# A change to a kernel

A Trainium2 kernel in raw Bass. Each change is traced through the code before it is run; then its result is given, and at the end why.

## The inputs

From the reference program:

~~~python
kernel_name = 'mk_xattn_ffn_d1_seqx_r8_d83af4'
~~~

The reference program's inputs, by name, type and shape:

~~~text
x: float32 [64, 64, 256]
ctx_2048: float32 [64, 64, 256]
mask_BxS2_ik0: int32 [64, 64]
L0_xattn_Wq: float32 [256, 256]
L0_xattn_bq: float32 [256]
L0_xattn_Wk: float32 [256, 256]
L0_xattn_bk: float32 [256]
L0_xattn_Wv: float32 [256, 256]
L0_xattn_bv: float32 [256]
L0_xattn_Wo: float32 [256, 256]
L0_xattn_bo: float32 [256]
L0_xattn_ln_gamma: float32 [256]
L0_xattn_ln_beta: float32 [256]
L0_xattn_residual_scale: float32 []
L0_ffn_norm_w: float32 [256]
L0_ffn_w_gv: float32 [2048, 256]
L0_ffn_w_out: float32 [256, 1024]
~~~

## The kernel

This version passes the check below. Parts that the changes do not touch are left out, as marked.

~~~python
from contextlib import ExitStack
import numpy as np
import concourse.bass as bass
from concourse import mybir
ALU = mybir.AluOpType
ACT = mybir.ActivationFunctionType
AX = mybir.AxisListType
F32 = mybir.dt.float32
BF16 = mybir.dt.bfloat16
F32R = mybir.dt.float32r
I32 = mybir.dt.int32
I16 = mybir.dt.int16
P = 128
BATCH, SEQ, D = 64, 64, 256
HEADS, HD = 16, 16
HIDDEN = 1024
TOKENS = BATCH * SEQ
GROUP = 512
TILES = GROUP // P
KC = D // P
# ... lines 21 to 23 left out
ROWS = HPC // SLOTS
BLOCK = P // ROWS
VS = HD + 1
HALVES = 2
LEAD = TILES // 2
# ... lines 29 to 37 left out
def nth(k, per_group, i):
    return k * per_group + i + 1
def first_group(k):
    return isinstance(k, int) and k == 0
# ... lines 42 to 53 left out
def cols(k):
    return slice(tiles(k)[0] * P, (last(k) + 1) * P)
# ... lines 56 to 59 left out
def build_program(nc, x, ctxT, maskT, slots, wqT, wkT, wvT, woT, bqc, bkc, bvc, bo, gamma, beta, rscale,
                  norm_w, wgvT, woutT, ident, out):
    stack = ExitStack()
    with stack:
        def sb(name, shape, dtype=F32):
            return stack.enter_context(nc.sbuf_tensor(name, shape, dtype))
        def sem(name):
            return stack.enter_context(nc.semaphore(name))
        w_q, w_k, w_v, w_o = (sb(n, [P, KC, D]) for n in ("w_q", "w_k", "w_v", "w_o"))
        w_q2, w_k2, w_v2 = ([sb(f"{n}_{part}", [P, KC, D], F32R) for part in ("high", "low")] for n in ("w_q", "w_k", "w_v"))
        w_gv8 = sb("w_gv8", [P, KC, 2 * HIDDEN], BF16)
        w_out8 = sb("w_out8", [P, HC, D], BF16)
        wraw = sb("wraw", [P, KC, 2 * HIDDEN])
        wraw2 = sb("wraw2", [P, HC, D])
        eye = sb("eye", [P, P])
        eye16 = sb("eye16", [P, P], BF16)
# ... lines 76 to 104 left out
        ctx_t = sb("ctx_t", [P, KC, GROUP])
        xhT = sb("xhT", [P, KC, GROUP])
        ctx_2 = [sb(f"ctx_{part}", [P, KC, GROUP], F32R) for part in ("high", "low")]
# ... lines 108 to 113 stand in the diff
        zr = sb("zr", [P, TILES, 2 * HPC])
        av = sb("av", [P, TILES, 2 * HPC, HD])
        avT = sb("avT", [P, TILES, KC, P])
# ... lines 117 to 150 left out
        y_end = sb("y_end", [P, LEAD, D])
        bank = [stack.enter_context(nc.psum_tensor(f"bank{i}", [P, GROUP], F32)) for i in range(3)]
        gv_ps = stack.enter_context(nc.psum_tensor("gv_ps", [P, 2, HIDDEN // GROUP, GROUP], F32))
        ffn_ps = stack.enter_context(nc.psum_tensor("ffn_ps", [P, GROUP], F32))
        gv_bank = [gv_ps[:, r // 2, r % 2, :] for r in range(ROWS)]
# ... lines 156 to 161 stand in the diff
            sem(n) for n in ("loaded_eye", "loaded_bias", "loaded_mask", "loaded_out", "loaded_norm"))
# ... lines 163 to 168 stand in the diff
        pool_set, vbd_set, eye16_ready = sem("pool_set"), sem("vbd_set"), sem("eye16_ready")
        stats1_done, mv1_done, ve1_done, rstd1_done = (sem(n) for n in ("stats1_done", "mv1_done", "ve1_done", "rstd1_done"))
        norm1_ready, xh_ready, xT_ready, xT_copied = sem("norm1_ready"), sem("xh_ready"), sem("xT_ready"), sem("xT_copied")
        w_split, ctx_high, ctx_split, x_high, x_split = (sem(n) for n in ("w_split", "ctx_high", "ctx_split", "x_high", "x_split"))
        w_high = sem("w_high")
        q_ready, q_copied = sem("q_ready"), sem("q_copied")
        k_ready, k_copied = sem("k_ready"), sem("k_copied")
        v_ready, v_copied = sem("v_ready"), sem("v_copied")
        scores_ready, exp_done, top_ready, probs_ready = (sem(n) for n in ("scores_ready", "exp_done", "top_ready", "probs_ready"))
        last_probs_ready = sem("last_probs_ready")
        weighed, zr_ready, av_ready = sem("weighed"), sem("zr_ready"), sem("av_ready")
        avT_ready, avT_copied = sem("avT_ready"), sem("avT_copied")
        o_ready, d_ready, stats2_done, mv2_done = (sem(n) for n in ("o_ready", "d_ready", "stats2_done", "mv2_done"))
        ve2_done, rstd2_ready, dg_ready, x1_ready = (sem(n) for n in ("ve2_done", "rstd2_ready", "dg_ready", "x1_ready"))
        xb_ready, stats3_done, mv3_done = sem("xb_ready"), sem("stats3_done"), sem("mv3_done")
        vm3_done, sq3_done, root3_done, cs_ready, norm3_ready = (
            sem(n) for n in ("vm3_done", "sq3_done", "root3_done", "cs_ready", "norm3_ready"))
        z_ready, zmax_ready, zd_done, zq_done, cg_ready = (sem(n) for n in ("z_ready", "zmax_ready", "zd_done", "zq_done", "cg_ready"))
        z8_ready, z8T_ready, z8T_copied = (sem(n) for n in ("z8_ready", "z8T_ready", "z8T_copied"))
        res_scale_done, res_scale_ready, res_ready = sem("res_scale_done"), sem("res_scale_ready"), sem("res_ready")
        gate_ready, value_ready, silu_ready, h_ready = (sem(n) for n in ("gate_ready", "value_ready", "silu_ready", "h_ready"))
        hmax_ready, hm_done, hq_done, h8_ready = (sem(n) for n in ("hmax_ready", "hm_done", "hq_done", "h8_ready"))
        h8T_ready, h8T_copied, y_ps_ready, y_ready = (sem(n) for n in ("h8T_ready", "h8T_copied", "y_ps_ready", "y_ready"))
        hd_ready, bounds_ready, means_ready, table_ready = (sem(n) for n in ("hd_ready", "bounds_ready", "means_ready", "table_ready"))
        rs_ready = sem("rs_ready")
        stored = sem("stored")
        stood_dve, stood_pool, stood_pe = sem("stood_dve"), sem("stood_pool"), sem("stood_pe")
# ... lines 196 to 204 left out
        def edge(k):
            return isinstance(k, int) and k in (0, LAST)
        def x_rows(k):
            return x_e[k // LAST] if edge(k) else x_m[k - 1]
        def ctx_cols(k, c):
# ... lines 210 to 218 stand in the diff
            step(LAST - 1, True, True, False)
            finish()
# ... lines 221 to 226 stand in the diff
                sp.dma_start(x_t[:, span(k), :], x_rows(k)).then_inc(x_loaded, 16)
            def load_xb(k):
# ... lines 229 to 235 stand in the diff
            sp.sem_inc(stored, 16 * LEAD)
            wgv_v = wgvT.rearrange("(c p) n -> p c n", p=P)
            load_x(0)
# ... lines 239 to 248 stand in the diff
            sp.dma_start(wraw[:, 1, :], wgv_v[:, 1, :]).then_inc(loaded_wffn[1], 16)
# ... lines 250 to 257 stand in the diff
            sp.wait_ge(x1_ready, nth(0, TILES, TILES - 1))
            load_xb(1)
            sp.wait_ge(xh_ready, nth(2, TILES, TILES - 1))
            load_x(3)
            for f in range(LAST + 1):
                k = f + 1
                if k < LAST:
                    sp.wait_ge(ctx_split, nth(k, KC, 1))
                    load_ctx(k + 1)
                for t in tiles(f):
                    if t == 2 and k + 3 <= LAST:
                        sp.wait_ge(xh_ready, nth(k + 2, TILES, TILES - 1))
                        load_x(k + 3)
                    if t == 2 and k < LAST:
                        sp.wait_ge(x1_ready, nth(k, TILES, TILES - 1))
                        load_xb(k + 1)
                    store(f, t)
            sp.wait_ge(stored, 16 * (TOKENS // P + LEAD))
        @block.gpsimd
        def _(pool):
# ... lines 278 to 280 left out
            def ahead_norm(k):
# ... lines 282 to 290 left out
            def x_norm(k):
# ... lines 292 to 297 left out
            def tops(k):
                if not first_group(k):
                    pool.wait_ge(probs_ready, nth(k - 1, 3, 2))
                    pool.wait_ge(last_probs_ready, nth(k - 1, 2, 1))
                stand()
                nc.gpsimd.tensor_copy(top[:, :], top_all[:, bass.ds(k * TILES, TILES)]).then_inc(top_ready, 1)
            def clip_last(k):
# ... lines 305 to 307 left out
                    stand()
                    p = probs[:, TILES - 1, 2 * i:2 * i + 2, :]
                    ts(p, p, top[:, TILES - 1:TILES], EXP_LOW, ALU.min, ALU.max).then_inc(last_probs_ready, 1)
# ... lines 311 to 317 stand in the diff
                    low_part(nc.gpsimd, xhT, xhT_2, c, k, x_split)
            def residual(k):
                pool.wait_ge(xb_loaded, 16 * (k + 1))
                stand()
                for t in tiles(k):
                    ins = tt(xb[:, t, :], xb[:, t, :], beta_b[:, :], ALU.add)
                ins.then_inc(xb_ready, 1)
            def out_norm(k, j):
# ... lines 326 to 329 left out
                pool.wait_ge(ve2_done, nth(k, HALVES, j))
                tt(rstd2[:, n], ve2[:, n], c_root[:, 0, n], ALU.pow).then_inc(rstd2_ready, 1)
            def feed_norm(k, j):
# ... lines 333 to 335 left out
                pool.wait_ge(vm3_done, nth(k, HALVES, j))
                tt(sq3[:, :, n], vm3[:, :, n], c_add[:, :, :], ALU.add).then_inc(sq3_done, 1)
                pool.wait_ge(sq3_done, nth(k, HALVES, j))
                tt(root3[:, :, n], sq3[:, :, n], c_root[:, :, n], ALU.pow).then_inc(root3_done, 1)
                pool.wait_ge(root3_done, nth(k, HALVES, j))
                if first_group(k):
                    pool.wait_ge(means_ready, 1)
                tt(z_sd[:, n], root3[:, 1, n], sq3[:, 1, n], ALU.mult).then_inc(norm3_ready, 1)
                tt(cs[:, n], root3[:, 1, n], c_gv[:, n], ALU.mult).then_inc(cs_ready, 1)
            def feed_scales(k, j):
                n = pair(j)
                pool.wait_ge(cs_ready, nth(k, HALVES, j))
# ... lines 348 to 351 left out
            def residual_scales(k, j):
                n = pair(j)
                tt(one_r1[:, n], root3[:, 0, n], ones[:, n], ALU.add).then_inc(res_scale_done, 1)
                tt(m_r1[:, n], root3[:, 0, n], mv3[:, n, 0], ALU.mult).then_inc(res_scale_done, 1)
                pool.wait_ge(res_scale_done, nth(k, 2 * HALVES, 2 * j + 1))
                tt(neg_m_r1[:, n], m_r1[:, n], c_neg[:, n], ALU.mult).then_inc(res_scale_ready, 1)
            def out_base(k, t):
                pool.wait_ge(res_scale_ready, nth(k, HALVES, t // 2))
                if not first_group(k):
                    pool.wait_ge(y_ready, nth(k - 1, TILES, t))
                stand()
                ts(res_t[:, t, :], x1[:, t, :], one_r1[:, t:t + 1], neg_m_r1[:, t:t + 1], ALU.mult, ALU.add).then_inc(res_ready, 1)
# ... lines 364 to 384 left out
            def step(k, attend, ahead, far):
# ... lines 386 to 413 left out
                if attend:
                    if len(halves(k)) > 1:
                        feed_norm(k, 1)
                    if 0 in halves(k):
                        feed_scales(k, 0)
                    for j in halves(k):
                        residual_scales(k, j)
            def first_step():
                split_x(1)
                pool.wait_ge(loaded_norm, 16 * 4)
# ... lines 424 to 437 stand in the diff
                            (gate_ready, LEAD), (value_ready, LEAD), (h8T_ready, LEAD), (y_ps_ready, LEAD)):
                pe.sem_inc(done, n)
            def output_bias():
                pe.wait_ge(loaded_out, 48)
                pe.wait_ge(bvrep_ready, 1)
                for c in range(KC):
                    mm = nc.tensor.matmul(ffn_ps[:, 0:D], bv_rep[:, c, :], w_o[:, c, :], start=c == 0, stop=c == KC - 1)
                mm.then_inc(wobv_ready, 1)
            def weight_sums(parts):
                pe.wait_ge(wsum_ready, parts[-1] + 1)
                if 0 in parts:
                    pe.wait_ge(bo_ready, 1)
                at = D + (0 not in parts)
                for c in parts:
                    mm = nc.tensor.matmul(ffn_ps[:, at:at + 1], ones[:, :], wsum[:, c:c + 1], start=c == parts[0], stop=c == parts[-1])
                mm.then_inc(wtot_ready, 1)
            def x_turn(k, c, where=None):
                if where is None:
# ... lines 456 to 465 stand in the diff
                    mm = nc.tensor.transpose(where[:, t * P:(t + 1) * P], xh[:, t, c * P:(c + 1) * P], eye[:, :])
                mm.then_inc(xT_ready, 1)
            def three_passes(where, still, moving, split=None):
                passes = [(i, a, b) for a, b in ((0, 0), (1, 0), (0, 1)) for i in range(KC)]
                for n, (i, a, b) in enumerate(passes):
                    if split is not None and b == 1:
                        pe.wait_ge(split, i + 1)
                    mm = nc.tensor.matmul(where, still(a, i), moving(b, i), start=n == 0, stop=n == len(passes) - 1)
# ... lines 474 to 480 stand in the diff
                else:
                    pe.wait_ge(x_split, nth(k, KC, 1))
                if where is None:
                    where = bank[Q_BANK[c]]
                    if c == 0:
# ... lines 486 to 492 stand in the diff
                if where is None:
                    where = bank[K_BANK[c]]
                    if c == 1:
# ... lines 496 to 502 stand in the diff
                    if half == 0:
                        pe.wait_ge(q_copied, nth(k, KC, 1))
                    else:
                        pe.wait_ge(k_copied, nth(k, KC, 1))
# ... lines 507 to 513 stand in the diff
                    pe.wait_ge(k_copied, nth(k, KC, 1))
# ... lines 515 to 520 stand in the diff
                    pe.wait_ge(exp_done, nth(k, TILES, 1))
                pe.sem_inc(stood_pe, 1)
                for c in range(KC):
# ... lines 524 to 532 left out
            def weigh(k, t, where=None):
# ... lines 534 to 537 left out
                if t == tiles(k)[0]:
                    pe.wait_ge(v_copied, nth(k, HALVES, halves(k)[-1]))
                if where is None:
                    where = bank[WEIGH_BANK[t]]
                    if 0 < t < 3 and not (isinstance(k, int) and k == LAST):
                        pe.wait_ge(xT_copied, nth(k + 1, KC, t - 1))
# ... lines 544 to 555 left out
            def av_turn(k, half, where=None):
# ... lines 557 to 565 left out
            def o_project(k, half, where=None):
                pe.wait_ge(avT_copied, nth(k, HALVES, half))
# ... lines 568 to 575 left out
                                              start=c == 0, stop=c == KC - 1)
                mm.then_inc(o_ready, 1)
# ... lines 578 to 583 stand in the diff
                    pe.wait_ge(y_ready, nth(k - 1, TILES, TILES - 1))
                pe.wait_ge(z8_ready, nth(k, TILES, last(k)))
# ... lines 586 to 591 left out
            def gate(k, t):
# ... lines 593 to 599 left out
            def value(k, t):
                half_rows(k, t, 0, h_ready).then_inc(value_ready, 1)
# ... lines 602 to 612 left out
            def h_turn(k, t):
                pe.wait_ge(h8_ready, nth(k, TILES, t))
                if ending(k):
                    if t > 1:
                        pe.wait_ge(y_ready, nth(k, TILES, t - 2))
                    elif k == LAST:
                        pe.wait_ge(y_ready, nth(k - 1, TILES, t + 2))
                    elif t == 1:
                        pe.wait_ge(k_copied, nth(LAST, KC, 1))
# ... lines 622 to 628 stand in the diff
                mm.then_inc(h8T_ready, 1)
            def down(k, t):
                pe.wait_ge(h8T_copied, nth(k, TILES, t))
                if first_group(k) and t == tiles(k)[0]:
# ... lines 633 to 636 left out
            def step(k, attend, ahead, far):
# ... lines 638 to 691 left out
            for c in range(KC):
                q_project(0, c, gv_bank[KC + c])
            pe.wait_ge(w_split, 2 * KC)
            for c in range(KC):
                k_project(0, c, bank[K_BANK[c]])
            pe.wait_ge(w_split, 3 * KC)
# ... lines 698 to 729 stand in the diff
                weigh(k, 1)
                gate(f, 0)
                value(f, 0)
                gate(f, 1)
                av_turn(k, 0)
                value(f, 1)
# ... lines 736 to 748 left out
                down(f, 2)
                gate(k, 1)
                h_turn(f, 3)
                value(k, 1)
                down(f, 3)
                h_turn(k, 0)
# ... lines 755 to 761 stand in the diff
                act.sem_inc(done, n)
            def weight_magnitudes(part):
                act.wait_ge(loaded_wffn[part], 16)
                raw, junk = ((wraw[:, 0, :], w_gv8[:, 0, :]), (wraw[:, 1, :], w_gv8[:, 1, :]), (wraw2[:, :, :], w_out8[:, :, :]))[part]
                nc.scalar.activation(junk, raw, ACT.Abs, accum_out=wsum[:, part:part + 1]).then_inc(wsum_ready, 1)
            def load_table(func):
                nc.scalar.activation(warm[:, :], ones[:, 0:1], func).then_inc(table_ready, 1)
            def x_evac(k, c, where=None):
                act.wait_ge(xT_ready, nth(k, KC, c))
                if c == 0 and not first_group(k):
                    act.wait_ge(x_split, nth(k - 1, KC, 1))
                n = cols(k)
                nc.scalar.activation(xhT[:, c, n], (bank[X_BANK[c]] if where is None else where)[:, n], ACT.Copy).then_inc(xT_copied, 1)
            def x_highs(k):
                if not first_group(k):
                    act.wait_ge(q_ready, nth(k - 1, KC, 1))
                n = cols(k)
# ... lines 779 to 791 stand in the diff
                    act.wait_ge(bqs_ready, 1)
                elif c == 0:
                    act.wait_ge(scores_ready, nth(k - 1, TILES, TILES - 1))
                n = cols(k)
                for s in range(SLOTS):
                    ins = nc.scalar.activation(q_bd[:, c, s, n], (bank[Q_BANK[c]] if where is None else where)[:, n], ACT.Identity,
                                               scale=slot_m[:, s:s + 1], bias=bq_s[:, c, s:s + 1])
                ins.then_inc(q_copied, 1)
            def k_evac(k, c, where=None):
                act.wait_ge(k_ready, nth(k, KC, c))
# ... lines 802 to 804 left out
                nc.scalar.activation(kT[:, c, n], (bank[K_BANK[c]] if where is None else where)[:, n], ACT.Identity,
                                     bias=bk_c[:, c:c + 1]).then_inc(k_copied, 1)
            def v_evac(k, half, where=None):
                act.wait_ge(v_ready, nth(k, HALVES, half))
# ... lines 809 to 817 left out
                ins.then_inc(v_copied, 1)
            def exps(k, t):
                act.wait_ge(scores_ready, nth(k, TILES, t // 2 * 2 + 1))
                if not first_group(k):
                    act.wait_ge(weighed, nth(k - 1, TILES, t))
                n = KC * SLOTS * SEQ
                nc.scalar.activation(probs[:, t, :, :], gv_all[:, :, t % 2 * n:t % 2 * n + n], ACT.Exp, scale=HD ** -0.5).then_inc(exp_done, 1)
# ... lines 825 to 830 left out
            def silu(k, t):
# ... lines 832 to 839 left out
            def h_quant(k, t):
# ... lines 841 to 847 left out
            def h_evac(k, t):
                act.wait_ge(h8T_ready, nth(k, TILES, t))
                nc.scalar.activation(h8T[:, t % 2, :, :].rearrange("p c n -> p (c n)"), ffn_bank(k, t)[:, :].bitcast(I16), ACT.Copy).then_inc(h8T_copied, 1)
            def av_evac(k, half, where=None):
                act.wait_ge(avT_ready, nth(k, HALVES, half))
                if half == 0 and not first_group(k):
                    act.wait_ge(o_ready, nth(k - 1, HALVES, 1))
                nc.scalar.activation(avT[:, 2 * half:2 * half + 2, :, :].rearrange("p t c n -> p (t c n)"),
                                     (bank[AV_BANK[half]] if where is None else where)[:, :], ACT.Copy).then_inc(avT_copied, 1)
            def step(k, attend, ahead, far):
# ... lines 858 to 908 left out
            def w_highs(i):
                act.wait_ge(loaded_w[i], 16)
                for c in range(KC):
                    nc.scalar.activation((w_q2, w_k2, w_v2)[i][0][:, c, :], (w_q, w_k, w_v)[i][:, c, :], ACT.Copy).then_inc(w_high, 1)
            w_highs(0)
            w_highs(1)
            for c in range(KC):
                x_evac(0, c, gv_bank[c])
# ... lines 917 to 952 stand in the diff
                z_evac(f)
                silu(f, 0)
                silu(f, 1)
                av_evac(k, 0)
                h_quant(f, 0)
# ... lines 958 to 965 left out
                silu(k, 0)
                h_quant(f, 3)
                silu(k, 1)
                h_evac(f, 3)
                h_quant(k, 0)
# ... lines 971 to 977 stand in the diff
            def link(ins):
                nonlocal n_chain
# ... lines 980 to 984 left out
            def aggregate(k, which, stat, mv, done, aggregated):
                dve.wait_ge(done, nth(k, TILES, which[-1]))
# ... lines 987 to 989 left out
            def ahead_stats(k):
                dve.wait_ge(x_loaded, 16 * (k + 1))
                for t in tiles(k):
                    nc.vector.bn_stats(stat1[:, t, :], x_t[:, t, :]).then_inc(stats1_done, 1)
            def ahead_aggregate(k):
                aggregate(k, tiles(k), stat1, mv1, stats1_done, mv1_done)
            def weight_scale(i):
# ... lines 997 to 999 left out
                nc.vector.tensor_scalar((c_gv, c_out)[i][:, :], ones[:, 0:TILES], wscale[:, i:i + 1], 1.0 / QB,
                                        ALU.mult, ALU.mult).then_inc(means_ready, 1)
                link(nc.vector.reciprocal(winv[:, i:i + 1], wscale[:, i:i + 1]))
            def weight_quant(part):
                raw, i, to = ((wraw[:, 0, :], 0, w_gv8[:, 0, :]), (wraw[:, 1, :], 0, w_gv8[:, 1, :]),
                              (wraw2[:, :, :].rearrange("p c n -> p (c n)"), 1, w_out8[:, :, :].rearrange("p c n -> p (c n)")))[part]
                nc.vector.tensor_scalar(raw.bitcast(I32), raw, winv[:, i:i + 1], 1.0, ALU.mult, ALU.min).then_inc(wround_ready, 1)
                dve.wait_ge(wround_ready, part + 1)
                nc.vector.tensor_scalar(to, raw.bitcast(I32), -1.0, None, ALU.max).then_inc(wtern_ready, 1)
            def clip(k, t):
# ... lines 1010 to 1016 left out
            def share(k, t, where=None):
                dve.wait_ge(weighed, nth(k, TILES, t))
                nc.vector.reciprocal(zr[:, t, :], weigh_bank(t, where)[:, :, HD]).then_inc(zr_ready, 1)
            def normalise(k, t, where=None):
# ... lines 1021 to 1027 left out
            def attend_out(k, j, where=None):
                where = bank[O_BANK[j]] if where is None else where
                dve.wait_ge(o_ready, nth(k, HALVES, j))
                for i in range(2):
                    nc.vector.tensor_tensor(d_t[:, 2 * j + i, :], where[:, i * D:(i + 1) * D], bo_b[:, :], ALU.add).then_inc(d_ready, 1)
            def attend_stats(k, j):
                for t in (2 * j, 2 * j + 1):
                    dve.wait_ge(d_ready, nth(k, TILES, t))
                    nc.vector.bn_stats(stat2[:, t, :], d_t[:, t, :]).then_inc(stats2_done, 1)
            def attend_aggregate(k, j):
                aggregate(k, (2 * j, 2 * j + 1), stat2, mv2, stats2_done, mv2_done)
            def attend_centre(k, j):
                dve.wait_ge(mv2_done, nth(k, TILES, 2 * j + 1))
                for t in (2 * j, 2 * j + 1):
                    nc.vector.scalar_tensor_tensor(out=dg[:, t, :], in0=d_t[:, t, :], scalar=mv2[:, t, 0:1],
                                                   in1=gamma_b[:, :], op0=ALU.subtract, op1=ALU.mult).then_inc(dg_ready, 1)
            def attend_residual(k, j):
# ... lines 1045 to 1052 left out
            def feed_stats(k, j):
                for t in (2 * j, 2 * j + 1):
                    dve.wait_ge(x1_ready, nth(k, TILES, t))
                    nc.vector.bn_stats(stat3[:, t, :], x1[:, t, :]).then_inc(stats3_done, 1)
            def feed_aggregate(k, j):
                aggregate(k, (2 * j, 2 * j + 1), stat3, mv3, stats3_done, mv3_done)
            def feed_scale(k, j):
                dve.wait_ge(mv3_done, nth(k, TILES, 2 * j + 1))
                for t in (2 * j, 2 * j + 1):
                    nc.vector.scalar_tensor_tensor(out=z_t[:, t, :], in0=x1[:, t, :], scalar=mv3[:, t, 0:1],
                                                   in1=norm_b[:, :], op0=ALU.subtract, op1=ALU.mult).then_inc(z_ready, 1)
            def feed_max(k, j):
                dve.wait_ge(z_ready, nth(k, TILES, 2 * j + 1))
                nc.vector.tensor_reduce(zmax[:, pair(j)], z_t[:, pair(j), :], AX.X, ALU.max, apply_absolute_value=True).then_inc(zmax_ready, 1)
            def feed_step(k, j):
# ... lines 1068 to 1072 left out
            def feed_recip(k, j):
                dve.wait_ge(zd_done, nth(k, HALVES, j))
                nc.vector.reciprocal(zq[:, pair(j)], zd[:, pair(j)]).then_inc(zq_done, 1)
            def feed_quant(k, j):
# ... lines 1077 to 1081 left out
            def hidden(k, t):
# ... lines 1083 to 1093 left out
            def hidden_max(k, t):
                b = t % 2
                dve.wait_ge(h_ready, nth(k, TILES, t))
                nc.vector.tensor_reduce(hmax[:, b:b + 1], h_t[:, b, :], AX.X, ALU.max, apply_absolute_value=True).then_inc(hmax_ready, 1)
            def hidden_step(k, t):
                c = slice(t % 2, t % 2 + 1)
                dve.wait_ge(hmax_ready, nth(k, TILES, t))
                nc.vector.tensor_scalar(hm[:, c], hmax[:, c], EPS, 1.0 / QB, ALU.max, ALU.mult).then_inc(hm_done, 1)
            def hidden_recip(k, t):
                c = slice(t % 2, t % 2 + 1)
                dve.wait_ge(hm_done, nth(k, TILES, t))
                nc.vector.reciprocal(hq[:, c], hm[:, c]).then_inc(hq_done, 1)
            def down_scale(k, t):
# ... lines 1107 to 1113 left out
            def feed_out(k, t):
# ... lines 1115 to 1122 left out
            def step(k, attend, ahead, far):
# ... lines 1124 to 1196 left out
            for done, n in ((stats1_done, LEAD), (mv1_done, LEAD), (probs_ready, 2), (zr_ready, LEAD), (av_ready, LEAD),
# ... lines 1198 to 1200 left out
                dve.sem_inc(done, n)
# ... lines 1202 to 1212 left out
            w_lows(1)
            for c in range(KC):
                dve.wait_ge(x_high, c + 1)
# ... lines 1216 to 1234 stand in the diff
            nc.vector.tensor_tensor(bo_b[:, :], ffn_ps[:, 0:D], bo_b[:, :], ALU.add).then_inc(bo_ready, 1)
# ... lines 1236 to 1274 stand in the diff
                share(k, 1)
                normalise(k, 0)
                normalise(k, 1)
                hidden(f, 0)
                hidden_max(f, 0)
# ... lines 1280 to 1317 left out
                hidden_max(k, 1)
                hidden_step(k, 1)
                feed_out(f, 3)
                hidden_recip(k, 1)
                down_scale(k, 0)
# ... lines 1323 to 1329 stand in the diff
    import concourse.bacc as bacc
    from concourse.bass_utils import run_bass_kernel_spmd
    def arr(a):
        return np.ascontiguousarray(np.asarray(a))
    def chunks(v):
# ... lines 1335 to 1355 left out
~~~

## The check

Each version is built for the chip and then run in the instruction-level simulator with its race detector on. The run must end, and the outputs must be finite and agree with the reference within bounds. A version can fail by a data race, a semaphore race, a deadlock, NaN or inf, wrong values, a read of memory that it has not written, or a refusal by the build. The simulator fills memory that was never written with NaN and refuses most reads of bytes that still belong to an earlier tile. The race detector takes semaphore waits and drains, with what follows from them, as order. Queue order serves between TensorE's matmuls and transposes, except in the row-tile case below; on another engine it does not order a compute instruction's write after an earlier compute instruction's read, whatever the distance. It also counts as data races, when nothing orders them, two engines on one PSUM bank and 32-partition quadrant, reads included; two matmuls from different row tiles of one tiling mode into one bank and quadrant; and two Pool instructions in which different Q7 cores both read or both write the same 16 partitions, the cores being counted from each operand's start partition. A wait on an engine's compute instruction covers its earlier compute instructions. Most reads of SBUF or PSUM bytes last written under another tensor's name are refused, padding included.

## Change 1, to the kernel above

~~~diff
--- before.py
+++ after.py
@@ -108,6 +108,8 @@
         xhT_2 = [sb(f"xhT_{part}", [P, KC, GROUP], F32R) for part in ("high", "low")]
         q_bd = sb("q_bd", [P, KC, SLOTS, GROUP])
         kT = sb("kT", [P, KC, GROUP])
+        ctx_first = [sb(f"ctx_first{c}", [P, LEAD * P]) for c in range(KC)]
+        ctx_first2 = [sb(f"ctx_first_{part}", [P, KC, LEAD * P], F32R) for part in ("high", "low")]
         v_bd = sb("v_bd", [P, TILES, HEADS, 2 * VS])
         probs = sb("probs", [P, TILES, ROWS, KC * SLOTS * SEQ])
         top = sb("top", [P, TILES])
@@ -156,6 +158,12 @@
         gv_all = gv_ps.rearrange("p a b n -> p (a b) n")
         def ffn_bank(k, t):
             return bank[1] if ending(k) and t % 2 else ffn_ps
+        def ctx_whole(k, c):
+            return ctx_first[c][:, :] if first_group(k) else ctx_t[:, c, cols(k)]
+        def ctx_part(k, part, c, n):
+            if first_group(k):
+                return ctx_first2[part][:, c, n.start - LEAD * P:n.stop - LEAD * P]
+            return ctx_2[part][:, c, n]
         def z_bank(k):
             return bank[0] if isinstance(k, int) and k == LAST else ffn_ps
         loaded_eye, loaded_bias, loaded_mask, loaded_out, loaded_norm = (
@@ -163,6 +171,7 @@
         loaded_w = [sem(f"loaded_w{n}") for n in "qkv"]
         loaded_wffn = [sem(f"loaded_wffn{part}") for part in range(KC + 1)]
         x_loaded, ctx_loaded, xb_loaded = sem("x_loaded"), sem("ctx_loaded"), sem("xb_loaded")
+        first_ctx_loaded = sem("first_ctx_loaded")
         chain = sem("chain")
         wsum_ready, wtot_ready, wround_ready, wtern_ready = (sem(n) for n in ("wsum_ready", "wtot_ready", "wround_ready", "wtern_ready"))
         bqs_ready, bvrep_ready, wobv_ready, bo_ready = (sem(n) for n in ("bqs_ready", "bvrep_ready", "wobv_ready", "bo_ready"))
@@ -210,9 +219,9 @@
             return ctx_e[k // LAST][:, c, :] if edge(k) else ctx_m[:, c, k - 1, :]
         def out_rows(k, t):
             return out_e[k // LAST][:, t - tiles(k)[0], :] if edge(k) else out_m[k - 1][:, t, :]
-        def steps(eng, first_step, step, finish):
+        def steps(eng, first_step, second_step, step, finish):
             first_step()
-            step(1, True, True, True)
+            second_step()
             for k in range(2, LAST - 2):
                 step(k, True, True, True)
             step(LAST - 2, True, True, True)
@@ -221,6 +230,9 @@
         def low_part(queue, whole, parts, c, k, done):
             n = slice(None) if k is None else cols(k)
             queue.tensor_tensor(parts[1][:, c, n], whole[:, c, n], parts[0][:, c, n].bitcast(F32), ALU.subtract).then_inc(done, 1)
+        def ctx_low(queue, k, c):
+            n = cols(k)
+            queue.tensor_tensor(ctx_part(k, 1, c, n), ctx_whole(k, c), ctx_part(k, 0, c, n).bitcast(F32), ALU.subtract).then_inc(ctx_split, 1)
         @block.sync
         def _(sp):
             def load_x(k):
@@ -229,7 +241,7 @@
                 sp.dma_start(xb[:, span(k), :], x_rows(k)).then_inc(xb_loaded, 16)
             def load_ctx(k):
                 for c in range(KC):
-                    sp.dma_start(ctx_t[:, c, cols(k)], ctx_cols(k, c)).then_inc(ctx_loaded, 16)
+                    sp.dma_start(ctx_whole(k, c), ctx_cols(k, c)).then_inc(first_ctx_loaded if first_group(k) else ctx_loaded, 16)
             def store(k, t):
                 sp.wait_ge(y_ready, nth(k, TILES, t))
                 sp.dma_start(out_rows(k, t), (y_end if k == LAST else y_t)[:, t, :]).then_inc(stored, 16)
@@ -239,10 +251,11 @@
             sp.dma_start(eye[:, :], ident).then_inc(loaded_eye, 16)
             load_ctx(0)
             sp.dma_start(w_v[:, :, :], wvT.rearrange("(c p) n -> p c n", p=P)).then_inc(loaded_w[2], 16)
-            sp.dma_start(wraw[:, 0, :], wgv_v[:, 0, :]).then_inc(loaded_wffn[0], 16)
+            load_ctx(1)
             sp.dma_start(mask_i[:, :], maskT).then_inc(loaded_mask, 16)
             sp.wait_ge(xh_ready, nth(0, TILES, last(0)))
             load_x(1)
+            sp.dma_start(wraw[:, 0, :], wgv_v[:, 0, :]).then_inc(loaded_wffn[0], 16)
             sp.dma_start(w_o[:, :, :], woT.rearrange("(c p) n -> p c n", p=P)).then_inc(loaded_out, 16)
             sp.dma_start(bv_c[:, :], bvc).then_inc(loaded_out, 16)
             sp.dma_start(bo_b[:, :], bo.partition_broadcast(P)).then_inc(loaded_out, 16)
@@ -250,8 +263,6 @@
             for dst, src in ((rs, rscale), (gamma_b, gamma), (beta_b, beta), (norm_b, norm_w)):
                 sp.dma_start(dst[:, :], src.partition_broadcast(P)).then_inc(loaded_norm, 16)
             load_xb(0)
-            sp.wait_ge(ctx_split, nth(0, KC, 1))
-            load_ctx(1)
             sp.dma_start(wraw2[:, :, :], woutT.rearrange("(c p) n -> p c n", p=P)).then_inc(loaded_wffn[2], 16)
             sp.wait_ge(xh_ready, nth(1, TILES, TILES - 1))
             load_x(2)
@@ -311,7 +322,7 @@
             def split_ctx(k):
                 pool.wait_ge(ctx_high, nth(k, KC, 1))
                 for c in range(KC):
-                    low_part(nc.gpsimd, ctx_t, ctx_2, c, k, ctx_split)
+                    ctx_low(nc.gpsimd, k, c)
             def split_x(k):
                 pool.wait_ge(x_high, nth(k, KC, 1))
                 for c in range(KC):
@@ -424,14 +435,32 @@
                 residual(0)
                 out_norm(0, 1)
                 tops(1)
+                ahead_norm(2)
                 feed_norm(0, 1)
+                x_norm(2)
                 residual_scales(0, 1)
-                ahead_norm(2)
-                x_norm(2)
+            def second_step():
+                feed_scales(0, 1)
+                clip_last(1)
+                out_base(0, 2)
+                out_base(0, 3)
+                split_x(2)
+                residual(1)
+                split_ctx(2)
+                out_norm(1, 0)
+                out_norm(1, 1)
+                ahead_norm(3)
+                feed_norm(1, 0)
+                tops(2)
+                feed_norm(1, 1)
+                x_norm(3)
+                feed_scales(1, 0)
+                residual_scales(1, 0)
+                residual_scales(1, 1)
             def finish():
                 step(LAST, True, False, False)
                 step(LAST + 1, False, False, False)
-            steps(pool, first_step, step, finish)
+            steps(pool, first_step, second_step, step, finish)
         @block.tensor
         def _(pe):
             for done, n in ((scores_ready, LEAD), (weighed, LEAD), (avT_ready, 1), (o_ready, 1), (v_ready, 1),
@@ -456,10 +485,8 @@
                     where = bank[X_BANK[c]]
                     if c == 0:
                         pe.wait_ge(k_copied, nth(k - 1, KC, 0))
-                    elif not first_group(k - 1):
+                    else:
                         pe.wait_ge(v_copied, nth(k - 1, HALVES, 1))
-                    else:
-                        pe.wait_ge(k_copied, nth(0, KC, 1))
                 for t in tiles(k):
                     if c == 0:
                         pe.wait_ge(xh_ready, nth(k, TILES, t))
@@ -474,7 +501,7 @@
                 return mm
             def project(k, c, w, src, where, done, split=None):
                 n = cols(k)
-                three_passes(where[:, n], lambda a, i: w[a][:, i, c * P:(c + 1) * P], lambda b, i: src[b][:, i, n], split).then_inc(done, 1)
+                three_passes(where[:, n], lambda a, i: w[a][:, i, c * P:(c + 1) * P], lambda b, i: src(b, i, n), split).then_inc(done, 1)
             def q_project(k, c, where=None):
                 if first_group(k):
                     pe.wait_ge(x_high, KC)
@@ -486,7 +513,7 @@
                         pe.wait_ge(avT_copied, nth(k - 1, HALVES, 1))
                     else:
                         pe.wait_ge(d_ready, nth(k - 1, TILES, 1))
-                project(k, c, w_q2, xhT_2, where, q_ready, x_split if first_group(k) else None)
+                project(k, c, w_q2, lambda b, i, n: xhT_2[b][:, i, n], where, q_ready, x_split if first_group(k) else None)
             def k_project(k, c, where=None):
                 if c == 0:
                     pe.wait_ge(ctx_split, nth(k, KC, 1))
@@ -496,7 +523,7 @@
                         pe.wait_ge(q_copied, nth(k, KC, 0))
                     else:
                         pe.wait_ge(d_ready, nth(k - 1, TILES, TILES - 1))
-                project(k, c, w_k2, ctx_2, where, k_ready)
+                project(k, c, w_k2, lambda b, i, n: ctx_part(k, b, i, n), where, k_ready)
             def v_project(k, half, where=None):
                 if where is None:
                     where = bank[V_BANK[half]]
@@ -507,7 +534,7 @@
                 for j in range(2):
                     t = 2 * half + j
                     mm = three_passes(where[:, j * D:(j + 1) * D],
-                                      lambda a, i: ctx_2[a][:, i, t * P:(t + 1) * P], lambda b, i: w_v2[b][:, i, :])
+                                      lambda a, i: ctx_part(k, a, i, slice(t * P, (t + 1) * P)), lambda b, i: w_v2[b][:, i, :])
                 mm.then_inc(v_ready, 1)
             def scores(k, t):
                 if t == tiles(k)[0]:
@@ -515,6 +542,7 @@
                     pe.wait_ge(q_copied, nth(k, KC, 1))
                     if isinstance(k, int) and k == 1:
                         pe.wait_ge(exp_done, nth(0, TILES, last(0)))
+                        pe.wait_ge(v_copied, nth(1, HALVES, 1))
                     elif not first_group(k):
                         pe.wait_ge(h_ready, nth(k - 2, TILES, TILES - 1))
                 elif t == 2:
@@ -578,6 +606,7 @@
             def z_turn(k):
                 if first_group(k):
                     pe.wait_ge(eye16_ready, 1)
+                    pe.wait_ge(means_ready, 2)
                 elif isinstance(k, int) and k == LAST:
                     pe.wait_ge(avT_copied, nth(k, HALVES, 0))
                 else:
@@ -622,7 +651,7 @@
                 elif t > tiles(k)[0]:
                     pe.wait_ge(y_ready, nth(k, TILES, t - 1))
                 elif first_group(k):
-                    pe.wait_ge(means_ready, 2)
+                    pe.wait_ge(xT_copied, nth(2, KC, 1))
                 h16 = ffn_bank(k, t)[:, :].bitcast(BF16)
                 for i in range(HC):
                     mm = nc.tensor.transpose(h16[:, i * P:(i + 1) * P], h8[:, t % 2, i * P:(i + 1) * P].bitcast(BF16), eye16[:, :])
@@ -698,32 +727,67 @@
             v_project(0, 1, bank[2])
             scores(0, 2)
             scores(0, 3)
+            pe.wait_ge(k_copied, nth(0, KC, 1))
+            k_project(1, 0, bank[1])
             output_bias()
+            x_turn(1, 0, bank[0])
             weigh(0, 2, bank[2])
-            weigh(0, 3, bank[0])
             pe.wait_ge(exp_done, nth(0, TILES, last(0)))
-            for c in range(KC):
-                x_turn(1, c, gv_bank[c])
+            weigh(0, 3, gv_bank[0])
+            pe.wait_ge(k_copied, nth(1, KC, 0))
+            x_turn(1, 1, bank[1])
+            pe.wait_ge(xT_copied, nth(1, KC, 0))
+            k_project(1, 1, bank[0])
             def first_step():
-                av_turn(0, 1)
-                o_project(0, 1)
-                q_project(1, 0)
+                av_turn(0, 1, gv_bank[3])
+                v_project(1, 0, gv_bank[1])
+                o_project(0, 1, bank[2])
                 weight_sums((0, 1))
-                q_project(1, 1)
-                for c in range(KC):
-                    k_project(1, c)
-                v_project(1, 0)
+                v_project(1, 1, gv_bank[2])
+                q_project(1, 0, bank[1])
+                pe.wait_ge(k_copied, nth(1, KC, 1))
+                q_project(1, 1, bank[0])
                 scores(1, 0)
                 scores(1, 1)
-                v_project(1, 1)
+                weight_sums((2,))
                 scores(1, 2)
                 scores(1, 3)
+                z_turn(0)
+                pe.wait_ge(d_ready, nth(0, TILES, TILES - 1))
                 weigh(1, 0)
-                z_turn(0)
-                x_turn(2, 0)
-                x_turn(2, 1)
+            def second_step():
+                weigh(1, 1, bank[0])
+                weigh(1, 2, bank[1])
                 pe.wait_ge(z8T_copied, nth(0, 1, 0))
-                weight_sums((2,))
+                x_turn(2, 0, ffn_ps)
+                weigh(1, 3)
+                gate(0, 2)
+                av_turn(1, 0)
+                pe.wait_ge(xT_copied, nth(2, KC, 0))
+                x_turn(2, 1, ffn_ps)
+                value(0, 2)
+                av_turn(1, 1)
+                gate(0, 3)
+                o_project(1, 0)
+                value(0, 3)
+                o_project(1, 1)
+                q_project(2, 0)
+                h_turn(0, 2)
+                q_project(2, 1)
+                down(0, 2)
+                k_project(2, 0)
+                h_turn(0, 3)
+                k_project(2, 1)
+                down(0, 3)
+                v_project(2, 0)
+                scores(2, 0)
+                scores(2, 1)
+                v_project(2, 1)
+                x_turn(3, 0)
+                scores(2, 2)
+                scores(2, 3)
+                x_turn(3, 1)
+                weigh(2, 0)
             def finish():
                 f, k = LAST - 1, LAST
                 z_turn(f)
@@ -755,7 +819,7 @@
                 h_turn(k, 1)
                 down(k, 0)
                 down(k, 1)
-            steps(pe, first_step, step, finish)
+            steps(pe, first_step, second_step, step, finish)
         @block.scalar
         def _(act):
             for done, n in ((exp_done, LEAD), (v_copied, 1), (avT_copied, 1), (silu_ready, LEAD), (h8_ready, LEAD), (h8T_copied, LEAD)):
@@ -779,13 +843,16 @@
                 for c in range(KC):
                     act.wait_ge(xT_copied, nth(k, KC, c))
                     nc.scalar.activation(xhT_2[0][:, c, n], xhT[:, c, n], ACT.Copy).then_inc(x_high, 1)
-            def ctx_highs(k):
-                act.wait_ge(ctx_loaded, 16 * KC * (k + 1))
-                if not first_group(k):
+            def ctx_highs(k, chunks=range(KC)):
+                if first_group(k):
+                    act.wait_ge(first_ctx_loaded, 16 * KC)
+                else:
+                    act.wait_ge(ctx_loaded, 16 * KC * k)
+                    act.wait_ge(ctx_high, nth(k - 1, KC, 1))
+                if not first_group(k) and not (isinstance(k, int) and k == 1):
                     act.wait_ge(v_ready, nth(k - 1, HALVES, 1))
-                n = cols(k)
-                for c in range(KC):
-                    nc.scalar.activation(ctx_2[0][:, c, n], ctx_t[:, c, n], ACT.Copy).then_inc(ctx_high, 1)
+                for c in chunks:
+                    nc.scalar.activation(ctx_part(k, 0, c, cols(k)), ctx_whole(k, c), ACT.Copy).then_inc(ctx_high, 1)
             def q_evac(k, c, where=None):
                 act.wait_ge(q_ready, nth(k, KC, c))
                 if c == 0 and first_group(k):
@@ -917,36 +984,61 @@
             x_highs(0)
             ctx_highs(0)
             w_highs(2)
-            for c in range(KC):
-                q_evac(0, c, gv_bank[KC + c])
+            ctx_highs(1, (0,))
+            q_evac(0, 0, gv_bank[KC])
+            ctx_highs(1, (1,))
+            q_evac(0, 1, gv_bank[KC + 1])
             k_evac(0, 0)
             k_evac(0, 1)
+            v_evac(0, 1, bank[2])
             exps(0, 2)
             exps(0, 3)
-            v_evac(0, 1, bank[2])
+            x_evac(1, 0, bank[0])
+            k_evac(1, 0, bank[1])
             act.wait_ge(pool_set, 10)
             weight_magnitudes(0)
-            for c in range(KC):
-                x_evac(1, c, gv_bank[c])
+            x_evac(1, 1, bank[1])
             x_highs(1)
             def first_step():
-                av_evac(0, 1)
-                ctx_highs(1)
+                av_evac(0, 1, gv_bank[3])
+                k_evac(1, 1, bank[0])
                 weight_magnitudes(1)
-                for c in range(KC):
-                    q_evac(1, c)
-                for c in range(KC):
-                    k_evac(1, c)
-                v_evac(1, 0)
+                v_evac(1, 0, gv_bank[1])
+                v_evac(1, 1, gv_bank[2])
+                q_evac(1, 0, bank[1])
+                q_evac(1, 1, bank[0])
+                weight_magnitudes(2)
                 exps(1, 0)
                 exps(1, 1)
-                v_evac(1, 1)
                 exps(1, 2)
                 exps(1, 3)
                 z_evac(0)
-                weight_magnitudes(2)
                 load_table(ACT.Silu)
-                x_evac(2, 0)
+            def second_step():
+                x_evac(2, 0, ffn_ps)
+                silu(0, 2)
+                av_evac(1, 0)
+                x_evac(2, 1, ffn_ps)
+                x_highs(2)
+                av_evac(1, 1)
+                silu(0, 3)
+                load_table(ACT.Exp)
+                h_quant(0, 2)
+                ctx_highs(2)
+                q_evac(2, 0)
+                h_evac(0, 2)
+                h_quant(0, 3)
+                q_evac(2, 1)
+                k_evac(2, 0)
+                h_evac(0, 3)
+                k_evac(2, 1)
+                v_evac(2, 0)
+                exps(2, 0)
+                exps(2, 1)
+                v_evac(2, 1)
+                exps(2, 2)
+                x_evac(3, 0)
+                exps(2, 3)
             def finish():
                 f, k = LAST - 1, LAST
                 load_table(ACT.Silu)
@@ -971,7 +1063,7 @@
                 h_evac(k, 0)
                 h_quant(k, 1)
                 h_evac(k, 1)
-            steps(act, first_step, step, finish)
+            steps(act, first_step, second_step, step, finish)
         @block.vector
         def _(dve):
             n_chain = 0
@@ -1216,19 +1308,22 @@
                 low_part(nc.vector, xhT, xhT_2, c, 0, x_split)
             for c in range(KC):
                 dve.wait_ge(ctx_high, c + 1)
-                low_part(nc.vector, ctx_t, ctx_2, c, 0, ctx_split)
+                ctx_low(nc.vector, 0, c)
             w_lows(2)
+            for c in range(KC):
+                dve.wait_ge(ctx_high, nth(1, KC, c))
+                ctx_low(nc.vector, 1, c)
             dve.wait_ge(loaded_mask, 16)
             dve.wait_ge(pool_set, 10)
             link(nc.vector.tensor_scalar(mask_f[:, :], mask_i[:, :], 0.5, None, ALU.is_gt))
             nc.vector.tensor_scalar(top_all[:, LEAD:LEAD + BATCH // 2], mask_f[:, :], EXP_HIGH - EXP_LOW, EXP_LOW, ALU.mult, ALU.add).then_inc(bounds_ready, 1)
             ahead_stats(1)
             ahead_aggregate(1)
+            nc.vector.tensor_copy(eye16[:, :], eye[:, :]).then_inc(eye16_ready, 1)
             dve.wait_ge(loaded_out, 48)
             for c in range(KC):
                 ins = nc.vector.tensor_scalar(bv_rep[:, c, :], ones[:, :], bv_c[:, c:c + 1], None, ALU.mult)
             ins.then_inc(bvrep_ready, 1)
-            nc.vector.tensor_copy(eye16[:, :], eye[:, :]).then_inc(eye16_ready, 1)
             clip(0, 2)
             clip(0, 3)
             dve.wait_ge(wobv_ready, 1)
@@ -1236,39 +1331,86 @@
             def first_step():
                 share(0, 2, bank[2])
                 normalise(0, 2, bank[2])
+                share(0, 3, gv_bank[0])
+                normalise(0, 3, gv_bank[0])
                 dve.wait_ge(loaded_norm, 64)
                 link(nc.vector.tensor_scalar(rs[:, :], rs[:, :], 0.0, 0.3, ALU.max, ALU.min))
-                share(0, 3, bank[0])
-                normalise(0, 3, bank[0])
                 nc.vector.tensor_scalar(rs2[:, :], rs[:, :], rs[:, 0:1], None, ALU.mult)
                 nc.vector.tensor_scalar(gamma_b[:, :], gamma_b[:, :], rs[:, 0:1], None, ALU.mult).then_inc(rs_ready, 1)
                 dve.wait_ge(bo_ready, 1)
                 dve.wait_ge(rs_ready, 1)
-                for c in range(KC):
-                    dve.wait_ge(ctx_high, nth(1, KC, c))
-                    low_part(nc.vector, ctx_t, ctx_2, c, 1, ctx_split)
-                attend_out(0, 1)
+                attend_out(0, 1, bank[2])
                 attend_stats(0, 1)
                 attend_aggregate(0, 1)
                 weight_scale(0)
-                attend_centre(0, 1)
                 ahead_stats(2)
                 ahead_aggregate(2)
+                attend_centre(0, 1)
                 attend_residual(0, 1)
                 feed_stats(0, 1)
                 feed_aggregate(0, 1)
-                weight_quant(0)
                 feed_scale(0, 1)
                 feed_max(0, 1)
-                weight_quant(1)
+                weight_scale(1)
                 feed_step(0, 1)
                 feed_recip(0, 1)
                 feed_quant(0, 1)
                 clip(1, 0)
+                weight_quant(0)
                 clip(1, 1)
                 clip(1, 2)
-                weight_scale(1)
+                weight_quant(1)
+            def second_step():
+                share(1, 0)
+                normalise(1, 0)
+                share(1, 1)
+                normalise(1, 1)
+                share(1, 2)
+                normalise(1, 2)
+                share(1, 3)
+                normalise(1, 3)
                 weight_quant(2)
+                hidden(0, 2)
+                hidden_max(0, 2)
+                hidden_step(0, 2)
+                hidden_recip(0, 2)
+                attend_out(1, 0)
+                attend_stats(1, 0)
+                attend_aggregate(1, 0)
+                hidden(0, 3)
+                hidden_max(0, 3)
+                hidden_step(0, 3)
+                hidden_recip(0, 3)
+                attend_out(1, 1)
+                attend_stats(1, 1)
+                attend_aggregate(1, 1)
+                attend_centre(1, 0)
+                down_scale(0, 2)
+                attend_residual(1, 0)
+                feed_stats(1, 0)
+                down_scale(0, 3)
+                attend_centre(1, 1)
+                feed_aggregate(1, 0)
+                attend_residual(1, 1)
+                feed_out(0, 2)
+                feed_scale(1, 0)
+                feed_stats(1, 1)
+                feed_aggregate(1, 1)
+                ahead_stats(3)
+                ahead_aggregate(3)
+                feed_max(1, 0)
+                feed_scale(1, 1)
+                feed_max(1, 1)
+                feed_out(0, 3)
+                feed_step(1, 0)
+                feed_step(1, 1)
+                feed_recip(1, 0)
+                feed_recip(1, 1)
+                feed_quant(1, 0)
+                clip(2, 0)
+                feed_quant(1, 1)
+                clip(2, 1)
+                clip(2, 2)
             def finish():
                 f, k = LAST - 1, LAST
                 share(k, 0)
@@ -1323,7 +1465,7 @@
                 down_scale(k, 1)
                 feed_out(k, 0)
                 feed_out(k, 1)
-            steps(dve, first_step, step, finish)
+            steps(dve, first_step, second_step, step, finish)
 def kernel(x, ctx_2048, mask_BxS2_ik0, L0_xattn_Wq, L0_xattn_bq, L0_xattn_Wk, L0_xattn_bk, L0_xattn_Wv,
            L0_xattn_bv, L0_xattn_Wo, L0_xattn_bo, L0_xattn_ln_gamma, L0_xattn_ln_beta,
            L0_xattn_residual_scale, L0_ffn_norm_w, L0_ffn_w_gv, L0_ffn_w_out):
~~~

### Trace

1. The diff, hunk by hunk.
- New SBUF: `ctx_first` (two of [P, 256] fp32) and `ctx_first2` (two of [P, 2, 256] F32R), 6 KiB per partition.
- Helpers `ctx_whole` and `ctx_part` send group 0 to the new buffers; new semaphore `first_ctx_loaded`; `steps` takes a `second_step`; `ctx_low` increments `ctx_split`.
- SP: `load_ctx(1)` moves ahead without its `ctx_split` wait; `wraw[:, 0]` loads later.
- Pool: `split_ctx` uses `ctx_low`; the first step is reordered and a second step is written out.
- PE: `x_turn` loses a branch; projections take lambdas; `scores(1, ·)` also waits on `v_copied`; `z_turn(0)` waits `means_ready` 2; `h_turn(0, 2)` waits `xT_copied` instead.
- PE prologue, first and second steps: new banks and order, with `weight_sums((2,))` moved up between scores.
- ACT: `ctx_highs` by chunks, with new counts; steps reordered.
- DVE: group 1's low parts move to the prologue, `eye16` moves earlier, `weight_scale(1)` moves earlier, and a second step is written out.

2. Do the new ctx indices fit? Group 0 has tiles 2 and 3, so `cols(0)` is 256..512 and `n.start - LEAD * P` gives 0..256. V tile 2 gives 0..128 and tile 3 gives 128..256. DMA writes `ctx_first`, ACT writes `ctx_first2[0]`, and DVE writes `ctx_first2[1]`, each before its reader. In range. The SBUF total cannot be formed from the printed lines.

3. Can the early `load_ctx(1)` hit live data? It writes `ctx_t`, which group 0 no longer touches. `ctx_highs(1)` waits `ctx_loaded` 16\*2\*1 = 32, both of its DMAs. `load_ctx(2)` waits `ctx_split` nth(1,2,1) = 4, and group 2 waits 64. `first_ctx_loaded` waits 32, both of its DMAs. No two loads overlap on one count.

4. `ctx_high`: group 0 makes 1 and 2, chunk 0 of group 1 makes 3, chunk 1 makes 4. DVE waits 1, 2, 3, 4 in turn. Pool's group 2 waits 6. `ctx_split` goes from DVE (4 increments) to Pool only after `ctx_high` 6, which follows `ctx_loaded` 64, which follows `ctx_split` 4. The increments are ordered.

5. Does `ctx_highs(2)` overwrite `ctx_2[0]` while it is read? It waits `v_ready` nth(1,2,1) = 4: one pre-increment, one from group 0, two from group 1. Both group 1 K projections are earlier on PE. DVE's low-part reads are behind `ctx_split` 4. Closed.

6. PE prologue banks. `k_project(1, 0, bank[1])` follows `k_copied` 2, after both group 0 K evacuations. `x_turn(1, 0, bank[0])` follows the same wait. `weigh(0, 2, bank[2])` waits `v_copied` for the V half that sat there. `weigh(0, 3, gv_bank[0])` follows `exp_done` 4. `x_turn(1, 1, bank[1])` follows `k_copied` 3, and `k_project(1, 1, bank[0])` follows `xT_copied` 3. Each earlier reader is covered.

7. Does the prologue stall? PE's `k_project(1, 0)` needs `ctx_split` 4, that is DVE after ACT's second chunk, which follows `q_evac(0, 0)`; its `q_ready` comes from an earlier PE matmul. `output_bias` needs `bvrep_ready`, which DVE issues before its clips. `x_evac(1, 0)` on ACT needs `x_turn(1, 0)`, which precedes `weigh(0, 2)` on PE. No cycle in the printed lines; Pool's prologue is left out.

8. First-step banks. `av_turn(0, 1, gv_bank[3])`, `v_project(1, 0, gv_bank[1])` and `v_project(1, 1, gv_bank[2])` follow `exp_done` 4. `scores(1, 0)` overwrites all four gv banks after `v_copied` 4. `gv_bank[0]`, read by `share(0, 3)` and `normalise(0, 3)`, and `gv_bank[3]`, read by `av_evac`, are behind `o_project`'s `avT_copied` wait, as the avT evacuation needs the normalised av. Closed as far as the printed lines go.

9. `ffn_ps` has tighter traffic. PE writes bias in 0:256, DVE reads it with `nc.vector.tensor_tensor(bo_b[:, :], ffn_ps[:, 0:D], ...)` and sets `bo_ready`. `weight_sums((0, 1))` waits `wsum_ready` 2 and `bo_ready`, then writes column 256 and sets `wtot_ready` 1. DVE's `weight_scale(0)` turns that total into `wscale[:, 0:1]`. Its first lines are left out, but the total exists only in `ffn_ps[:, 256]` and only DVE's `weight_scale` turns it into `wscale`, so it must read that bank.

10. Is that read finished before the next PE write to the bank? `weight_sums((2,))` runs `at = D + (0 not in parts)`, so it writes column 257 of the same `ffn_ps`, all 128 partitions. It waits only `pe.wait_ge(wsum_ready, 3)`; `bo_ready` is skipped because 0 is not in `parts`. The old place stood behind `pe.wait_ge(z8T_copied, nth(0, 1, 0))`, which needs `z8_ready`, hence DVE's `feed_quant(0, 1)`, after `weight_scale(0)`. That order is gone.

11. Does another wait between `weight_sums((0, 1))` and `weight_sums((2,))` bring it back?
- `v_project(1, 1, gv_bank[2])` has a given bank, so no wait.
- `q_project(1, 0, bank[1])` waits `x_split` 4, from Pool's `split_x(1)`, which follows ACT's `x_highs(1)`. Its `d_ready` wait belongs to `where is None`.
- `k_copied` 4, `q_copied` 4, `exp_done` 4 and `v_copied` 4 come from ACT, whose instructions there depend on PE work and DMA loads.
- `wsum_ready` 3 is ACT's `weight_magnitudes(2)`, behind `loaded_wffn[2]` and `q_evac(1, 1)`.

DVE meanwhile must wait `o_ready`, then run `attend_out`, stats and aggregate before `weight_scale(0)`. The latest DVE event PE has seen is the normalised av and `bo_ready`, both earlier than that read. Nothing printed orders the read against the write.

12. Different columns do not help: the Trainium skill's PSUM page says two engines on one bank and 32-partition quadrant at once collide whatever the columns, and asks for semaphore guards by bank. The check counts such a pair as a data race.

13. Remaining places. `z_turn(0)` waits `means_ready` 2, so both weight scales precede its write to `ffn_ps`; it guards the later write, not `weight_sums((2,))`. `x_turn(2, 0, ffn_ps)` follows `z8T_copied`, `x_turn(2, 1, ffn_ps)` follows `xT_copied` 5, and `h_turn(0, 2)` waits `xT_copied` 6. The `means_ready` wait is met because `wtot_ready` 2 precedes it on PE. The second step's `load_table` and operands are of kinds already legal.

14. The ctx move, bank swaps and counts close where lines are printed. What remains is PE's `weight_sums((2,))` against DVE's `weight_scale(0)` on `ffn_ps`, unordered on every schedule as far as the wait graph shows. The read sits in left-out lines, though the data flow forces it. The forecast is a data race reported as a PSUM bank conflict, ahead of any value error.

Verdict before the run: it fails with a data race (chance of passing: 15 in 100).

### Result

The version failed with a data race.

~~~text
PsumBankConflict: PSUM bank conflict (core 0): PE WRITE(ffn_ps) and the earlier DVE READ(ffn_ps) both use PSUM bank 7, partitions 0-31, and nothing orders them: the earlier instruction is DVE instruction #48 and engine PE is only synchronized with DVE instructions through #38.
Prior Instruction I-5377 : DVE TensorScalarPtr wait:S[wtot_ready]>=1 out=[dt.float32@wscale_set:[[2, 128], [1, 1]]] in=[dt.float32@ffn_ps_set+256:[[512, 128], [1, 1]], 0.0000019073486328125, 0.00001] op0=AluOpType.mult reverse0=False op1=AluOpType.max reverse1=False apply_transpose=False is_tensor_scalar_addr=False is_scalar_tensor_tensor=False is_tensor_tensor_scan=False negate_second_output=False  update:S[chain]++1
Current Instruction I-1300 :  PE Matmult wait:S[wsum_ready]>=3 out=[dt.float32@ffn_ps_set+257:[[512, 128], [1, 1]]] in=[dt.float32@wsum_set+2:[[4, 128], [1, 1]], dt.float32@ones_set:[[128, 128], [1, 128]]] start_tensor_calc=True stop_tensor_calc=True tile_size=(128, 128) tile_position=(0, 0)  update:S[wtot_ready]++1
~~~

## Trying a fix

Steps 9 to 11 found this. I-1300, the PE matmul of `weight_sums((2,))` into column 257, waits only `wsum_ready` 3; I-5377 is the column 256 read of `weight_scale(0)`. PE has synchronized with DVE only through #38, before read #48. `means_ready` 1 follows that read, so it can order them.

~~~diff
--- before.py
+++ after.py
@@ -477,4 +477,6 @@
                 if 0 in parts:
                     pe.wait_ge(bo_ready, 1)
+                else:
+                    pe.wait_ge(means_ready, 1)
                 at = D + (0 not in parts)
                 for c in parts:
~~~

DVE issues the first `means_ready` increment after its `ffn_ps` read, so the new wait covers that read. The DVE path to it needs `o_ready` and `wtot_ready` 1, both from earlier PE work, and no later PE event in the printed lines, so no cycle appears. `weight_scale(1)` still gets `wtot_ready` 2. The main risk is a second fault hidden in the rewritten steps, whose bank tables and several waits are left out. Chance of passing: 80 in 100.

The patched version passed the check.

The run confirms that a wait on `means_ready` 1 orders the read in `weight_scale(0)` before `weight_sums((2,))`, without a deadlock; the patched version was not run on a chip. It cures the fault and keeps every move of the change. It gives up an overlap: `scores(1, 2)` and later PE work now stand behind DVE's first scale. The same wait could stand before the call in `first_step`.

## Why change 1 failed

The rule is the check's: two engines on one PSUM bank and 32-partition quadrant need an order, though the columns differ. The Trainium skill's PSUM page agrees. Before the change, `pe.wait_ge(z8T_copied, nth(0, 1, 0))` gave that order, since it needed `feed_quant(0, 1)`, which DVE issues after `weight_scale(0)`.

On a chip, a TensorE write overlapping a VectorE read there raises `PSUM_COLLISION` and mostly corrupts the read, by the same page; whether these two overlap in time is not run.

The trace in hindsight. The forecast was right. Steps 9 to 11 decided it, and they hold: the order through `z8T_copied` was gone and no wait in between restored it.

Step 9 rested on the left-out head of `weight_scale`; the message settles that inference by printing the read of `ffn_ps` into `wscale`. Steps 7 and 8 also leaned on left-out Pool and evacuation lines; the run of the patched version, with the same moves kept, found no fault there. The trace named no second fault, and the run showed none.

To carry over. When a matmul into a shared PSUM bank is moved ahead of a semaphore wait, check which other engine's earlier read or write of that bank the wait had ordered, even if the columns differ.
